# A change to a kernel

A Trainium2 kernel in raw Bass. Each change is traced through the code before it is run; then its result is given, and at the end why.

## The inputs

From the reference program:

~~~python
kernel_name = 'mk_adaln_ffn_d2_seqx_r4_14c0d7'
~~~

The reference program's inputs, by name, type and shape:

~~~text
x: float32 [8, 256, 256]
cond_8: float32 [8, 8]
L0_cond_W_base: float32 [256, 256]
L0_cond_b_base: float32 [256]
L0_cond_As: float32 [8, 16, 256]
L0_cond_Bs: float32 [8, 256, 16]
L0_ffn_ln_g: float32 [256]
L0_ffn_ln_b: float32 [256]
L0_ffn_aw1: float32 [256, 1024]
L0_ffn_ab1: float32 [1024]
L0_ffn_aw2: float32 [1024, 256]
L0_ffn_ab2: float32 [256]
L0_ffn_gate_w: float32 [256, 6]
L0_ffn_gate_b: float32 [6]
L0_ffn_ew1: float32 [6, 256, 512]
L0_ffn_eb1: float32 [6, 512]
L0_ffn_ew2: float32 [6, 512, 256]
L0_ffn_eb2: float32 [6, 256]
L0_ffn_gens: float32 [4, 256, 256]
L0_ffn_gc_w: float32 [512, 1]
L0_ffn_gc_b: float32 [1]
L1_cond_weight: float32 [8, 256, 256]
L1_cond_mask: float32 [256, 256]
L1_cond_bias: float32 [256]
L1_ffn_router_w: float32 [256, 14]
L1_ffn_rms_w: float32 [14, 256]
L1_ffn_w1: float32 [14, 256, 512]
L1_ffn_w2: float32 [14, 512, 256]
L1_ffn_rms_w_s: float32 [2, 256]
L1_ffn_w1_s: float32 [2, 256, 512]
L1_ffn_w2_s: float32 [2, 512, 256]
~~~

## The kernel

This version passes the check below. Parts that the changes do not touch are left out, as marked.

~~~python
import math
from contextlib import ExitStack
import concourse.bass as bass
import numpy as np
from concourse import mybir
F32 = mybir.dt.float32
I32 = mybir.dt.int32
U32 = mybir.dt.uint32
ALU = mybir.AluOpType
ACT = mybir.ActivationFunctionType
AX = mybir.AxisListType
RMAX = bass.bass_isa.ReduceOp.max
P = 128
B, TOK, D = 8, 256, 256
T = B * TOK
NT = T // P
PER_BATCH = TOK // P
KC = D // P
HID = 512
HC = HID // P
UNIT = KC * HID + HC * D
W2_AT = KC * HID
SLOTS = 16
TOPK = 2
BLK = 512
NBLK = T // BLK
GENS = 4
LANES = 16
TBLOCKS = D // LANES
WCHUNK = 1024
RWIDE = (NT * 7, NT * 14)
NWCHUNK = TBLOCKS * D // WCHUNK
GROUP = 4
NGROUPS = NT // GROUP
WARM_UP = 4
DENSE_BEFORE = (0, 2)
EXPERTS = (6, 14)
DENSE_SLOT = (8, 0)
EXPERT_SLOT = (10, 2)
def routed_tiles(n_experts):
    n = (TOPK * T + n_experts * (P - 1)) // P
    return n + n % 2
TILES = tuple(routed_tiles(e) for e in EXPERTS)
_Q = math.sqrt(177.0)
# ... lines 45 to 52 left out
CONSTS = {}
# ... lines 54 to 56 left out
NCONSTS = sum(n for _, n in CONSTS.values())
ROWS = {}
# ... lines 59 to 62 left out
NROWS = sum(n for _, n in ROWS.values())
COLS = {}
# ... lines 65 to 68 left out
NCOLS = sum(n for _, n in COLS.values())
class Step:
    def __init__(self, n, k, i=None):
        self.n, self.k, self.i = n, k, i
    def has(self, lag):
        return self.i is not None or 0 <= self.k - lag < self.n
    def tile(self, lag):
        return self.k - lag + (0 if self.i is None else self.i * 2)
    def slot(self, lag):
        return (self.k - lag) % 2
    def turn(self, lag):
        return (self.k - lag) // 2 + (0 if self.i is None else self.i)
def unrolled(n, lags, step):
    for k in range(n + lags):
        step(Step(n, k))
def pipeline(eng, n, lags, step):
    lead = lags + 2 + lags % 2
    for k in range(lead):
        step(Step(n, k))
    with eng.Fori(0, (n - lead) // 2) as i:
        for k in range(2):
            step(Step(n, lead + k, i))
    for k in range(n, n + lags):
        step(Step(n, k))
class Chain:
    def __init__(self, eng, sem, per):
        self.eng, self.sem, self.per = eng, sem, per
        self.base, self.k = 0, 0
    def start(self, item):
        self.base, self.k = item * self.per, 0
    def did(self, instruction):
        self.k += 1
        assert self.k <= self.per
        instruction.then_inc(self.sem, 1)
    def wait(self):
        self.eng.wait_ge(self.sem, self.base + self.k)
    def then(self, instruction):
        self.did(instruction)
        self.wait()
def after(eng, sem, step, lag, back, per=1):
    if step.i is None and step.k - lag - back < 0:
        return
    eng.wait_ge(sem, (step.tile(lag) - back + 1) * per)
def two_layers(nc, x_rows, x_cols, cond, lora, rows, cols, units0, units1, eb1, eb2, gens, gens_t,
               w1c, mask1c, consts, identity2, out):
    ctx = ExitStack()
    with ctx:
        def sb(name, shape, dt=F32):
            return ctx.enter_context(nc.sbuf_tensor(name, shape, dt))
        def sem(name):
            return ctx.enter_context(nc.semaphore(name))
        queue = [nc.dram_tensor(f"queue{l}", (TILES[l] * P, D), F32, kind="Internal").ap() for l in range(2)]
        answer = [nc.dram_tensor(f"answer{l}", (TILES[l] * P, D), F32, kind="Internal").ap() for l in range(2)]
        wbot_dram = nc.dram_tensor("wbot", (B, D, D), F32, kind="Internal").ap()
        units = sb("units", [P, SLOTS, UNIT])
        z_all = sb("z_all", [P, NT, D])
        znt = sb("znt", [P, KC, T])
        res = sb("res", [P, NT, D])
# ... lines 127 to 137 left out
        top = sb("top", [P, NT, 8])
        top_i = sb("top_i", [P, NT, 8], U32)
        gate_w8 = sb("gate_w8", [P, TOPK, NT])
        pos_i = sb("pos_i", [P, TOPK, NT], I32)
        table = sb("table", [P, 2, max(TILES)], I32)
        small = sb("small", [P, 32])
# ... lines 144 to 152 left out
        def cn(name):
            at, n = CONSTS[name]
            return con[:, at:at + n]
        ident, upper, ones, lane_mask, iota_e, iota_t = (
            cn(n) for n in ("ident", "upper", "ones", "lanes", "iota_e", "iota_t"))
        def r(name):
            at, n = ROWS[name]
            return row[:, at:at + n]
        def cl(name):
            at, n = COLS[name]
            return col[:, at:at + n]
# ... lines 164 to 168 left out
        def cut(at, n):
            return ring[:, at:at + n], at + n
# ... lines 171 to 186 left out
        at = 0
        q_row = z_all[:, NT - 2:NT, :]
        v, at = cut(at, 2 * D)
        q_col = v.rearrange("p (s k t) -> p s k t", s=2, k=KC)
# ... lines 191 to 198 left out
        def mats(slot):
            return units[:, slot, :].rearrange("p (g k c) -> p g k c", g=GENS, k=KC)
        A_, AT_, A2_, TR_, PU_, V_ = (mats(s) for s in range(6))
        weff = units[:, 6:8, :].rearrange("p s n -> p (s n)").rearrange("p (b k o) -> p b k o", b=B, k=KC)
        eb1_sb = units[:, 6:8, :].rearrange("p s n -> p (s n)")[:, 0:EXPERTS[0] * HID]
        eb2_sb = z_all[:, 0:EXPERTS[0], :].rearrange("p e d -> p (e d)")
        wbot = units[:, 14:16, :].rearrange("p s n -> p (s n)").rearrange("p (b k o) -> p b k o", b=B, k=KC)
        cond_w = [weff, wbot]
# ... lines 207 to 223 left out
        for l, (slot, at) in enumerate(((7, EXPERTS[0] * HID - UNIT), (15, 0))):
            scratch.append(units[:, slot, at:at + 6 * RWIDE[l]].rearrange("p (a n) -> p a n", a=6))
        picked = sb("picked", [P, NT, TOPK])
        small_e = sb("small_e", [P, 4, 16])
        ps = [ctx.enter_context(nc.psum_tensor(f"ps{i}", [P, 512], F32)) for i in range(8)]
# ... lines 229 to 236 left out
        s_rows = sem("rows_loaded")
        s_xt = [sem(f"x_cols_loaded{i}") for i in range(NGROUPS)]
        s_x = [sem(f"x_rows_loaded{i}") for i in range(NGROUPS)]
        s_unit1 = [sem(f"unit1_{i}_loaded") for i in range(SLOTS)]
        s_wc = sem("masked_weights_loaded")
# ... lines 242 to 249 left out
        s_norm = sem("norm_steps")
        s_allmax = sem("norm_maximum")
        s_scaled = sem("gens_scaled")
        s_prod = sem("exp_products")
        s_tr = sem("exp_transposes")
        s_poly = sem("exp_polynomial_steps")
        s_low = sem("exp_low_terms")
        s_trc = sem("exp_transposes_copied")
        s_sqp = sem("square_products")
        s_sqc = sem("square_copied")
        s_sqt = sem("square_transposes")
        s_sqtc = sem("square_transposes_copied")
        s_rp = sem("rotation_products")
        s_rc = sem("rotation_copied")
        s_kron = sem("kron_made")
        s_wmul = sem("chunk_masked")
        s_wmm = sem("chunk_product")
        s_wev = sem("chunk_copied")
        s_rms = sem("unit_scaled")
        class Layer:
            pass
        L = []
        for l in range(2):
            y = Layer()
            y.cond_mm = sem(f"cond_product{l}")
            y.stat = sem(f"row_steps{l}")
            y.sq = sem(f"squares_summed{l}")
            y.pow = sem(f"rstd_steps{l}")
            y.norm = sem(f"normalised{l}")
            y.zt = sem(f"z_transposed{l}")
            y.ztc = sem(f"z_transpose_copied{l}")
            y.lg = sem(f"logits_product{l}")
            y.lgc = sem(f"logits_copied{l}")
            y.route = sem(f"route_steps{l}")
            y.expd = sem(f"route_exp{l}")
            y.ranked = sem(f"ranks_copied{l}")
            y.rank = sem(f"rank_products{l}")
            y.scat = [sem(f"rows_scattered{l}_{i}") for i in range(2)]
            y.qload = [sem(f"queue_tile_loaded{l}_{i}") for i in range(2)]
            y.qt = sem(f"queue_transposed{l}")
            y.qtc = sem(f"queue_transpose_copied{l}")
            y.h = sem(f"hidden_product{l}")
            y.hb = sem(f"hidden_biased{l}")
            y.ha = sem(f"hidden_activated{l}")
            y.ht = sem(f"hidden_transposed{l}")
            y.htc = sem(f"hidden_transpose_copied{l}")
            y.o = sem(f"answer_product{l}")
            y.oc = sem(f"answer_copied{l}")
            y.ostore = [sem(f"answer_stored{l}_{i}") for i in range(2)]
            y.gather = [sem(f"answers_gathered{l}_{g}") for g in range(NGROUPS)]
            y.dh = sem(f"dense_hidden_product{l}")
            y.da = sem(f"dense_hidden_activated{l}")
            y.do = sem(f"dense_product{l}")
            y.doc = sem(f"dense_copied{l}")
            L.append(y)
        s_res = sem("residual_added")
        s_dabel = sem("dense_output_steps")
        s_mixa = sem("mix_first")
        s_mix = sem("mix_both")
        s_mt = sem("mix_transposed")
        s_mtc = sem("mix_transpose_copied")
        s_rot = sem("rotated")
        s_dot = sem("gate_dot")
        s_sig = sem("gate_made")
        s_less = sem("mix_less_dense")
        s_x1 = sem("x1_made")
        s_xtr = sem("x1_transposed")
        s_xtc = sem("x1_transpose_copied")
        s_fin = sem("final_steps")
        FINAL_STEPS = 2
        DABEL_STEPS = 3
        ROW_STEPS = (3, 1)
        POW_STEPS = (2, 3)
        ENTRY_LAG = (0, 4)
        ROUTE_STEPS = (32, 37)
        HID_LAG, HT_LAG, OUT_LAG, STORE_LAG = 2, 3, 4, 5
        BOTH_STEP = 7
        SCALE_AT = 5
        EARLY = EXPERTS[0]
        def all_scattered(eng, y):
            eng.wait_ge(y.scat[0], 16 * TOPK * EARLY)
            eng.wait_ge(y.scat[1], 16 * TOPK * (NT - EARLY))
        block = ctx.enter_context(nc.Block())
        @block.sync
        def _(sp):
            sp.dma_start(crep[:, :], cond).then_inc(s_cond, 16)
            sp.dma_start(setup[:, 0:4 * D], lora).then_inc(s_cond, 16)
            sp.dma_start(A_, gens).then_inc(s_gens, 16)
            sp.dma_start(row[:, :], rows).then_inc(s_rows, 16)
            def load_x(g):
                at = slice(g * GROUP, (g + 1) * GROUP)
                sp.dma_start(x_all_t[:, at, :, :].rearrange("p t k j -> p t (k j)"),
                             x_cols[at, :, :].rearrange("t p n -> p t n")).then_inc(s_xt[g], 16)
                sp.dma_start(res[:, at, :], x_rows.rearrange("(t p) d -> p t d", p=P)[:, at, :]).then_inc(s_x[g], 16)
            load_x(0)
            sp.dma_start(con[:, :], consts).then_inc(s_small, 16)
            sp.dma_start(col[:, :], cols).then_inc(s_small, 16)
            for g in range(1, NGROUPS):
                load_x(g)
            sp.dma_start(ident2, identity2).then_inc(s_id2, 16)
            sp.dma_start(AT_, gens_t).then_inc(s_gens_t, 16)
            for s in range(6):
                sp.dma_start(units[:, 8 + s, :], units0[s]).then_inc(s_units0, 16)
            def zero_queue(l):
                sp.dma_start(queue[l].rearrange("(n p) d -> p n d", p=P),
                             zeros.unsqueeze(1).broadcast_to([P, TILES[l], D])).then_inc(s_qzero[l], 16)
            sp.wait_ge(s_zero, 2)
            zero_queue(0)
            sp.wait_ge(L[0].cond_mm, NT)
            for s in range(6, 8):
                sp.dma_start(units[:, 8 + s, :], units0[s]).then_inc(s_units0, 16)
            sp.dma_start(eb1_sb, eb1).then_inc(s_eb, 16)
            zero_queue(1)
            sp.wait_ge(L[0].scat[0], 16 * TOPK * EARLY)
            sp.dma_start(eb2_sb, eb2).then_inc(s_eb, 16)
            def load_masked(q):
                if q == 0:
                    sp.wait_ge(s_rc, 2)
                at = slice(q * WCHUNK, (q + 1) * WCHUNK)
                sp.dma_start(wch[q], w1c[:, at]).then_inc(s_wc, 16)
                sp.dma_start(mch[q], mask1c[:, at]).then_inc(s_wc, 16)
            def routed(l):
                y = L[l]
                all_scattered(sp, y)
                def step(st):
                    if st.has(0):
                        s, t = st.slot(0), st.tile(0)
                        after(sp, y.qt, st, 0, 2)
                        sp.dma_start(q_row[:, s, :], queue[l][bass.ds(t * P, P), :]).then_inc(y.qload[s], 16)
                    if l == 0 and st.i is None and 2 <= st.k < 2 + NWCHUNK:
                        load_masked(st.k - 2)
                    if st.has(STORE_LAG):
                        s, t = st.slot(STORE_LAG), st.tile(STORE_LAG)
                        sp.wait_ge(y.oc, t + 1)
                        sp.dma_start(answer[l][bass.ds(t * P, P), :], q_out[:, s, :]).then_inc(y.ostore[s], 16)
                pipeline(sp, TILES[l], STORE_LAG, step)
            routed(0)
            tb = WCHUNK // D
            for q in range(NWCHUNK):
                sp.wait_ge(s_wev, 2 * q + 2)
                for b in range(B):
                    sp.dma_start(
                        wbot_dram[b].rearrange("(tb tl) o -> tl tb o", tl=LANES)[:, q * tb:(q + 1) * tb, :],
                        mch[q][b * LANES:(b + 1) * LANES, :].rearrange("p (tb o) -> p tb o", tb=tb)
                    ).then_inc(s_wst, 16)
            sp.wait_ge(L[0].o, TILES[0])
            sp.wait_ge(L[0].oc, TILES[0])
            sp.wait_ge(s_wst, 16 * B * NWCHUNK)
            sp.wait_ge(s_rc, 3)
            for s in range(8):
                sp.dma_start(units[:, s, :], units1[s]).then_inc(s_unit1[s], 16)
                if s == 1:
                    for b in range(B):
                        sp.dma_start(wbot[:, b, :, :], wbot_dram[b].rearrange("(k p) o -> p k o", p=P)).then_inc(s_wbot, 16)
            sp.wait_ge(L[0].do, NT)
            for s in (8, 9):
                sp.dma_start(units[:, s, :], units1[s]).then_inc(s_unit1[s], 16)
            sp.wait_ge(s_mix, NT)
            sp.wait_ge(s_x1, NT)
            sp.wait_ge(L[1].cond_mm, NT)
            for s in range(10, SLOTS):
                if s == SLOTS - 1:
                    sp.wait_ge(L[1].route, ROUTE_STEPS[1])
# ... lines 413 to 415 left out
            def store(st):
                if st.has(0):
                    s, t = st.slot(0), st.tile(0)
                    sp.wait_ge(s_fin, (t + 1) * FINAL_STEPS)
                    sp.dma_start(out_v[bass.ds(t, 1), :, :].rearrange("a p d -> (a p) d"),
                                 res[:, bass.ds(t, 1), :].rearrange("p a d -> p (a d)")).then_inc(s_out[s], 16)
            pipeline(sp, NT, 0, store)
            for s in range(2):
                sp.wait_ge(s_out[s], 16 * NT // 2)
        @block.gpsimd
        def _(pool):
            nc.gpsimd.memset(half[:, :], -0.5).then_inc(s_zero, 1)
            pool.wait_ge(s_zero, 2)
            def entry(l):
                y, q = L[l], ENTRY_LAG[l]
                powers = Chain(pool, y.pow, POW_STEPS[l])
                def step(st):
                    if l == 0 and st.k == 0:
                        pool.wait_ge(s_norm, 3)
                        nc.gpsimd.partition_all_reduce(small[:, 1:2], small[:, 0:1], P, RMAX).then_inc(s_allmax, 1)
                    if not st.has(q):
                        return
                    s, t = st.slot(q), st.tile(q)
                    powers.start(t)
                    pool.wait_ge(y.sq, t + 1)
                    after(pool, y.norm, st, q, 2)
                    powers.then(nc.gpsimd.tensor_scalar(var[:, s:s + 1], sq_sum[:, s:s + 1], 1.0 / D,
                                                        (1e-5, 1.1920929e-07)[l], ALU.mult, ALU.add))
                    powers.did(nc.gpsimd.tensor_tensor(rstd[:, s:s + 1], var[:, s:s + 1], half[:, :], ALU.pow))
                    if l == 1:
                        powers.wait()
                        powers.did(nc.gpsimd.tensor_tensor(inv[:, t:t + 1], var[:, s:s + 1], rstd[:, s:s + 1], ALU.mult))
                    if l == 0:
                        pool.wait_ge(s_x[t // GROUP], 16)
                        nc.gpsimd.tensor_tensor(res[:, t, :], c_row[:, s, :], res[:, t, :], ALU.add).then_inc(s_res, 1)
                unrolled(NT, q, step)
            def low_terms():
                pool.wait_ge(s_id2, 16)
                pool.wait_ge(s_poly, 3 * GENS)
                low = Chain(pool, s_low, 3 * GENS)
                for g in range(GENS):
                    a, a2 = (v[:, g, :, :].rearrange("p k c -> p (k c)") for v in (A_, A2_))
                    low.did(nc.gpsimd.tensor_scalar(y2_a2, a2, Y2, None, ALU.mult))
                    low.then(nc.gpsimd.tensor_tensor(a, a, ident2, ALU.add))
                    low.then(nc.gpsimd.tensor_tensor(a, a, y2_a2, ALU.add))
            def scatter(l):
                y = L[l]
                pool.wait_ge(y.route, ROUTE_STEPS[l])
                pool.wait_ge(y.norm, NT)
                pool.wait_ge(s_qzero[l], 16)
                for t in range(NT):
                    for k in range(TOPK):
                        nc.gpsimd.indirect_dma_start(
                            queue[l], bass.IndirectOffsetOnAxis(pos_i[:, k, t:t + 1].bitcast(U32), 0),
                            z_all[:, t, :], None).then_inc(y.scat[t >= EARLY], 16)
            def mask_weights():
                pool.wait_ge(s_rc, 2)
                nc.gpsimd.tensor_tensor(kron.rearrange("p (b t) -> p b t", t=LANES),
                                        lane_mask.unsqueeze(1).broadcast_to([P, B, LANES]),
                                        crep[:, :].unsqueeze(2).broadcast_to([P, B, LANES]), ALU.mult).then_inc(s_kron, 1)
                pool.wait_ge(s_wc, 32 * NWCHUNK)
                for q in range(NWCHUNK):
                    nc.gpsimd.tensor_tensor(wch[q], wch[q], mch[q], ALU.mult).then_inc(s_wmul, 1)
            def gather(l):
                y = L[l]
                for s in range(2):
                    pool.wait_ge(y.ostore[s], 16 * TILES[l] // 2)
                if l == 0:
                    pool.wait_ge(y.oc, TILES[0])
                if l == 1:
                    all_scattered(pool, y)
                for t in range(NT):
                    for k in range(TOPK):
                        to = z_all[:, t, :] if k == 0 else second[:, t, :]
                        nc.gpsimd.indirect_dma_start(
                            to, None, answer[l],
                            bass.IndirectOffsetOnAxis(pos_i[:, k, t:t + 1].bitcast(U32), 0)).then_inc(y.gather[t // GROUP], 16)
            entry(0)
            low_terms()
            scatter(0)
            mask_weights()
            gather(0)
            entry(1)
            scatter(1)
            gather(1)
        @block.scalar
        def _(act):
            def entry(l):
                y, q = L[l], ENTRY_LAG[l]
                def step(st):
                    if st.has(q + 3):
                        t = st.tile(q + 3)
                        act.wait_ge(y.zt, t + 1)
                        nc.scalar.copy(znt[:, :, t * P:(t + 1) * P],
                                       ps[(6, 5)[l]][:, 0:D].rearrange("p (k j) -> p k j", k=KC)).then_inc(y.ztc, 1)
                    if l == 1 and st.has(3):
                        s, t = st.slot(3), st.tile(3)
                        act.wait_ge(s_xtr, t + 1)
                        after(act, y.cond_mm, st, 3, 2)
                        nc.scalar.copy(x_t[:, s, :, :].rearrange("p k t -> p (k t)"), ps[2][:, 0:D]).then_inc(s_xtc, 1)
                    if st.has(q):
                        s, t = st.slot(q), st.tile(q)
                        act.wait_ge(y.stat, t * ROW_STEPS[l] + (2, 1)[l])
                        after(act, y.pow, st, q, 2, POW_STEPS[l])
                        after(act, y.sq, st, q, 1)
                        if l == 0:
                            nc.scalar.activation(act_junk, c_row[:, s, :], ACT.Square, bias=neg_mean[:, s:s + 1],
                                                 accum_out=sq_sum[:, s:s + 1]).then_inc(y.sq, 1)
                        else:
                            nc.scalar.activation(act_junk, c_row[:, s, :], ACT.Square,
                                                 accum_out=sq_sum[:, s:s + 1]).then_inc(y.sq, 1)
                    if l == 1 and st.has(0):
                        s, t = st.slot(0), st.tile(0)
                        act.wait_ge(s_mt, t + 1)
                        after(act, s_rot, st, 0, 2)
                        nc.scalar.copy(m_col[:, s, :, :].rearrange("p k t -> p (k t)"), ps[0][:, 0:D]).then_inc(s_mtc, 1)
                    if l == 1 and st.has(1):
                        s, t = st.slot(1), st.tile(1)
                        act.wait_ge(s_dot, t + 1)
                        after(act, s_x1, st, 1, 2)
                        nc.scalar.activation(gate[:, s:s + 1], rot_dot[:, s:s + 1], ACT.Sigmoid,
                                             bias=abel_dot[:, t:t + 1]).then_inc(s_sig, 1)
                    g, turned = divmod(st.k - SCALE_AT, 2)
                    if l == 0 and 0 <= g < GENS:
                        act.wait_ge(s_norm, 8)
                        if turned:
                            act.wait_ge(s_gens_t, 16)
                        w = (A_, AT_)[turned][:, g, :, :].rearrange("p k c -> p (k c)")
                        nc.scalar.activation(w, w, ACT.Identity, scale=small_i[:, 3:4].bitcast(F32)).then_inc(s_scaled, 1)
                if l == 1:
                    act.wait_ge(L[0].do, NT)
                    act.wait_ge(s_dabel, NT * DABEL_STEPS)
                unrolled(NT, q + 3, step)
            def route_exp(l):
                y = L[l]
                act.wait_ge(y.route, 3)
                e2 = scratch[l][:, 2, 0:NT]
                nc.scalar.activation(e2, e2, ACT.Exp).then_inc(y.expd, 1)
                if l == 1:
                    e = scratch[l][:, 1, 0:NT * EXPERTS[1]]
                    nc.scalar.activation(e, e, ACT.Exp).then_inc(y.expd, 1)
            def ranks(l):
                y = L[l]
                act.wait_ge(y.rank, 2)
                for a, bank in ((4, 7), (5, 6)):
                    n = NT * EXPERTS[l]
                    nc.scalar.copy(scratch[l][:, a, 0:n], ps[bank][:, 0:n]).then_inc(y.ranked, 1)
# ... lines 563 to 575 left out
            def routed(l):
                y = L[l]
                def step(st):
                    if st.has(HID_LAG):
                        s, t = st.slot(HID_LAG), st.tile(HID_LAG)
                        if l == 0:
                            act.wait_ge(y.hb, t + 1)
                            nc.scalar.activation(q_hid[:, s, :], q_hid[:, s, :], ACT.Gelu).then_inc(y.ha, 1)
                        else:
                            act.wait_ge(y.h, t + 1)
                            after(act, y.ht, st, HID_LAG, 2)
                            nc.scalar.activation(q_hid[:, s, :], ps[2 + s][:, :], ACT.Silu).then_inc(y.ha, 1)
                    if l == 0 and st.has(HT_LAG):
                        s, t = st.slot(HT_LAG), st.tile(HT_LAG)
# ... lines 590 to 592 left out
                    if l == 0 and st.has(0):
                        s, t = st.slot(0), st.tile(0)
# ... lines 595 to 600 left out
            def dense(l, blocks, after_routed, between=None):
# ... lines 602 to 605 left out
                def one(i):
                    for c in range(2 * HC):
                        if between and c == 4:
                            between(l)
                        act.wait_ge(y.dh, 2 * HC * i + c + 1)
                        if l == 0:
                            nc.scalar.activation(hid_col[:, c, :], ps[2 + c % 4][:, :], ACT.Gelu,
                                                 bias=ab1[:, c:c + 1]).then_inc(y.da, 1)
                        else:
                            nc.scalar.activation(hid_col[:, c, :], ps[2 + c % 4][:, :], ACT.Silu).then_inc(y.da, 1)
                if len(blocks) == 1:
                    one(blocks[0])
                else:
                    with act.Fori(blocks[0], blocks[-1] + 1) as i:
                        one(i)
# ... lines 621 to 633 left out
        def _(dve):
            V = nc.vector
# ... lines 636 to 653 left out
            def entry(l):
                y, q = L[l], ENTRY_LAG[l]
                stat = Chain(dve, y.stat, ROW_STEPS[l])
                E = EXPERTS[l]
                def step(st):
                    if st.has(q + 2):
                        s, t = st.slot(q + 2), st.tile(q + 2)
                        dve.wait_ge(y.pow, t * POW_STEPS[l] + 2)
                        dve.wait_ge(y.stat, (t + 1) * ROW_STEPS[l])
                        if l == 0:
                            V.scalar_tensor_tensor(z_all[:, t, :], g_row[:, s, :], rstd[:, s:s + 1], r("ln_b"),
                                                   ALU.mult, ALU.add).then_inc(y.norm, 1)
                        else:
                            V.tensor_scalar(z_all[:, t, :], c_row[:, s, :], rstd[:, s:s + 1], None, ALU.mult
                                            ).then_inc(y.norm, 1)
                    if st.has(q + 4):
                        s, t = st.slot(q + 4), st.tile(q + 4)
                        dve.wait_ge(y.lg, t + 1)
                        if l == 0:
                            V.tensor_tensor(logits[:, t, 0:E], ps[7][:, 0:E], r("gate_b")[:, 0:E], ALU.add).then_inc(y.lgc, 1)
                        else:
                            dve.wait_ge(y.pow, (t + 1) * POW_STEPS[1])
                            V.tensor_scalar(logits[:, t, 0:E], ps[6][:, 0:E], inv[:, t:t + 1], None, ALU.mult).then_inc(y.lgc, 1)
                    if l == 1 and st.has(2):
                        s, t = st.slot(2), st.tile(2)
                        dve.wait_ge(s_sig, t + 1)
                        dve.wait_ge(s_less, t + 1)
                        V.scalar_tensor_tensor(res[:, t, :], less[:, s, :], gate[:, s:s + 1], res[:, t, :],
                                               ALU.mult, ALU.add).then_inc(s_x1, 1)
                    if st.has(q):
                        s, t = st.slot(q), st.tile(q)
                        stat.start(t)
                        dve.wait_ge(y.cond_mm, t + 1)
                        after(dve, y.sq, st, q, 2)
                        after(dve, y.norm, st, q, 2)
                        if l == 0:
                            after(dve, s_res, st, q, 2)
                            stat.then(V.scalar_tensor_tensor(c_row[:, s, :], ps[t % 4][:, 0:D], 1.0, r("b_base"),
                                                             ALU.mult, ALU.add, accum_out=row_sum[:, s:s + 1]))
                            stat.then(V.tensor_scalar(neg_mean[:, s:s + 1], row_sum[:, s:s + 1], -1.0 / D, None, ALU.mult))
                            stat.did(V.scalar_tensor_tensor(g_row[:, s, :], c_row[:, s, :], neg_mean[:, s:s + 1], r("ln_g"),
                                                            ALU.add, ALU.mult))
                        else:
                            stat.did(V.tensor_tensor(c_row[:, s, :], ps[3 + s][:, 0:D], r("bias1"), ALU.add))
                    if l == 0 and st.k == SCALE_AT - 2:
                        scaling()
                    if l == 1 and st.has(1):
                        s, t = st.slot(1), st.tile(1)
                        dve.wait_ge(s_rot, t + 1)
                        after(dve, s_sig, st, 1, 2)
                        after(dve, s_dot, st, 1, 1)
                        V.scalar_tensor_tensor(dve_junk, ps[(1, 7)[s]][:, 0:D], 1.0, r("gate_nonabel"),
                                               ALU.mult, ALU.mult, accum_out=rot_dot[:, s:s + 1]).then_inc(s_dot, 1)
                        after(dve, s_x1, st, 1, 2)
                        V.tensor_tensor(less[:, s, :], ps[(1, 7)[s]][:, 0:D], abel[:, t, :], ALU.subtract).then_inc(s_less, 1)
                unrolled(NT, q + 4, step)
            def route(l):
# ... lines 711 to 713 left out
                def te(v):
                    return v.rearrange("p (t e) -> p t e", e=E)
                def et(v):
                    return v.rearrange("p (e t) -> p e t", t=NT)
                both, tot = (scratch[l][:, a, 0:NT * E] for a in range(2))
                first, other = (onehot[:, k, 0:NT * E] for k in range(TOPK))
                cum = scratch[l][:, 3, 0:NT * E]
                e2, den, w_a, w_b = (scratch[l][:, 2, a * NT:(a + 1) * NT] for a in range(4))
                dve.wait_ge(y.lgc, NT)
                wide = 8 if l == 0 else 16
                for t in range(NT):
                    i = V.max(top[:, t, :], logits[:, t, 0:wide])
# ... lines 726 to 731 left out
                ch.then(V.tensor_tensor(e2.unsqueeze(2), top[:, :, 1:2], top[:, :, 0:1], ALU.subtract))
                ch.then(V.tensor_copy(picked[:, :, :], top_i[:, :, 0:TOPK]))
                for k, v in enumerate((first, other)):
                    ch.did(V.tensor_tensor(te(v), iota_e[:, 0:E].unsqueeze(1).broadcast_to([P, NT, E]),
# ... lines 736 to 740 left out
            def queues(l, begun):
# ... lines 742 to 744 left out
                if l == 0:
                    ch.then(V.tensor_scalar(den, e2, 1.0, None, ALU.add))
                    ch.then(V.reciprocal(gate_w8[:, 0, :], den))
                    ch.then(V.tensor_tensor(gate_w8[:, 1, :], e2, gate_w8[:, 0, :], ALU.mult))
                else:
                    ch.then(V.tensor_reduce(den, te(tot), AX.X, ALU.add))
                    ch.then(V.reciprocal(w_a, den))
# ... lines 752 to 774 left out
                for k, v in enumerate((first, other)):
                    ch.then(V.tensor_tensor(te(v), te(v), te(tot), ALU.mult))
                    ch.then(V.tensor_reduce(cum[:, k * NT:(k + 1) * NT], te(v), AX.X, ALU.add))
                    ch.then(V.tensor_copy(pos_i[:, k, :], cum[:, k * NT:(k + 1) * NT]))
                at_or_before = scratch[l][:, 0:3, :].rearrange("p a n -> p (a n)")[:, 0:NQ * E].rearrange("p (q e) -> p q e", e=E)
                ch.then(V.tensor_tensor(at_or_before, iota_t[:, 0:NQ].unsqueeze(2).broadcast_to([P, NQ, E]),
# ... lines 781 to 787 left out
            def norms(half):
                dve.wait_ge(s_gens, 16)
                n = GENS // 2
                V.tensor_reduce(small[:, 4 + half * n * KC:4 + (half + 1) * n * KC],
                                A_[:, half * n:(half + 1) * n].rearrange("p g k c -> p (g k) c"), AX.X, ALU.add,
                                apply_absolute_value=True).then_inc(s_norm, 1)
            def largest_norm():
                dve.wait_ge(s_norm, 2)
                V.tensor_reduce(small[:, 0:1], small[:, 4:4 + GENS * KC], AX.X, ALU.max).then_inc(s_norm, 1)
            def scaling():
                dve.wait_ge(s_allmax, 1)
                n = Chain(dve, s_norm, 16)
                n.start(0)
                n.k = 3
                n.then(V.tensor_scalar(small_i[:, 0:1], small[:, 1:2].bitcast(I32), 23, None, ALU.logical_shift_right))
                n.then(V.tensor_scalar(small_i[:, 1:2], small_i[:, 0:1], -126.0, 1.0, ALU.add, ALU.max))
                n.then(V.tensor_scalar(small_i[:, 1:2], small_i[:, 1:2], 100.0, None, ALU.min))
                n.then(V.tensor_scalar(small_i[:, 2:3], small_i[:, 1:2], -1.0, 127.0, ALU.mult, ALU.add))
                n.then(V.tensor_scalar(small_i[:, 3:4], small_i[:, 2:3], 23, None, ALU.logical_shift_left))
# ... lines 807 to 810 left out
                def m(v, g):
                    return v[:, g, :, :].rearrange("p k c -> p (k c)")
                def stt(o, a, c, b):
                    return V.scalar_tensor_tensor(o, a, c, b, ALU.mult, ALU.add)
# ... lines 815 to 843 left out
            def masked_weights():
                for q in range(NWCHUNK):
                    for a in range(2):
                        dve.wait_ge(s_wmm, 2 * q + a + 1)
                        V.tensor_copy(mch[q][:, a * 512:(a + 1) * 512], ps[2 * q + a][:, :]).then_inc(s_wev, 1)
            def routed(l):
                y = L[l]
                if l == 0:
                    dve.wait_ge(s_eb, 32)
                def step(st):
                    if l == 0 and st.has(HID_LAG):
                        s, t = st.slot(HID_LAG), st.tile(HID_LAG)
                        at = dve.value_load(table[0:1, 1, bass.ds(t, 1)], min_val=0, max_val=(EXPERTS[0] - 1) * D)
                        dve.wait_ge(y.h, t + 1)
                        after(dve, y.ht, st, HID_LAG, 2)
                        V.tensor_tensor(q_hid[:, s, :], ps[2 + s][:, :], eb1_sb[:, bass.ds(at * 2, HID)], ALU.add).then_inc(y.hb, 1)
                    if l == 1 and st.has(HT_LAG):
                        s, t = st.slot(HT_LAG), st.tile(HT_LAG)
                        dve.wait_ge(y.ht, t + 1)
                        after(dve, y.o, st, HT_LAG, 2)
                        V.tensor_copy(q_hidc[:, s, :, :].rearrange("p c t -> p (c t)"), ps[4 + s][:, :]).then_inc(y.htc, 1)
                    if l == 1 and st.has(0):
                        s, t = st.slot(0), st.tile(0)
                        dve.wait_ge(y.qt, t + 1)
                        after(dve, y.h, st, 0, 2)
                        V.tensor_copy(q_col[:, s, :, :].rearrange("p k t -> p (k t)"), ps[s][:, 0:D]).then_inc(y.qtc, 1)
                    if st.has(OUT_LAG):
                        s, t = st.slot(OUT_LAG), st.tile(OUT_LAG)
                        if l == 0:
                            at = dve.value_load(table[0:1, 1, bass.ds(t, 1)], min_val=0, max_val=(EXPERTS[0] - 1) * D)
                        dve.wait_ge(y.o, t + 1)
                        if st.i is not None or st.k - OUT_LAG >= 2:
                            dve.wait_ge(y.ostore[s], 16 * st.turn(OUT_LAG))
                        if l == 0:
                            V.tensor_tensor(q_out[:, s, :], ps[6 + s][:, 0:D], eb2_sb[:, bass.ds(at, D)], ALU.add).then_inc(y.oc, 1)
                        else:
                            V.tensor_copy(q_out[:, s, :], ps[6 + s][:, 0:D]).then_inc(y.oc, 1)
                pipeline(dve, TILES[l], STORE_LAG, step)
            def rotation():
                dve.wait_ge(s_rp, 3)
                V.tensor_copy(rot[:, :, :].rearrange("p k c -> p (k c)"), ps[7][:, :]).then_inc(s_rc, 1)
            def scale_unit(u):
                dve.wait_ge(s_unit1[u], 16)
                for k in range(KC):
                    w = units[:, u, k * HID:(k + 1) * HID]
                    V.tensor_scalar(w, w, rms[:, u, k:k + 1], None, ALU.mult).then_inc(s_rms, 1)
            def add_dense(t):
                dve.wait_ge(L[1].do, t + 1)
                V.tensor_tensor(res[:, t, :], ps[6 + t % 2][:, 0:D], res[:, t, :], ALU.add).then_inc(L[1].doc, 1)
            def mix(t):
                dve.wait_ge(L[0].gather[t // GROUP], 16 * TOPK * GROUP)
                V.tensor_scalar(z_all[:, t, :], z_all[:, t, :], gate_w8[:, 0, t:t + 1], None, ALU.mult).then_inc(s_mixa, 1)
                dve.wait_ge(s_mixa, t + 1)
                V.scalar_tensor_tensor(z_all[:, t, :], second[:, t, :], gate_w8[:, 1, t:t + 1], z_all[:, t, :],
                                       ALU.mult, ALU.add).then_inc(s_mix, 1)
            def dense(l, blocks, scaled):
                y = L[l]
                if blocks[0] == 0:
                    dve.sem_inc(y.doc, 1)
                    dabel = Chain(dve, s_dabel, DABEL_STEPS)
                    if l == 0:
                        dve.wait_ge(s_res, NT)
                for i in blocks:
                    for u in scaled[i - blocks[0]]:
                        scale_unit(u)
                    for t in range(4 * i, 4 * i + 4):
                        if l == 1:
                            add_dense(t)
                            continue
                        dve.wait_ge(y.do, t + 1)
                        V.tensor_tensor(abel[:, t, :], ps[6 + t % 2][:, 0:D], r("ab2"), ALU.add).then_inc(y.doc, 1)
                        dve.wait_ge(y.doc, t + 2)
                        dabel.start(t)
                        dabel.then(V.scalar_tensor_tensor(dense_junk, abel[:, t, :], 1.0, r("gate_abel"),
                                                          ALU.mult, ALU.mult, accum_out=abel_dot[:, t:t + 1]))
                        dabel.did(V.tensor_scalar(abel_dot[:, t:t + 1], abel_dot[:, t:t + 1], r("gate_c")[:, 0:1], None, ALU.add))
                        dabel.did(V.tensor_tensor(res[:, t, :], abel[:, t, :], res[:, t, :], ALU.add))
                        if i >= NBLK // 2:
                            for m in range(2 * (t - NT // 2), 2 * (t - NT // 2) + 2):
                                mix(m)
            def final(tiles):
                fin = Chain(dve, s_fin, FINAL_STEPS)
                for t in tiles:
                    fin.start(t)
                    dve.wait_ge(L[1].gather[t // GROUP], 16 * TOPK * GROUP)
                    dve.wait_ge(L[1].doc, t + 2)
                    fin.then(V.scalar_tensor_tensor(res[:, t, :], z_all[:, t, :], gate_w8[:, 0, t:t + 1],
                                                    res[:, t, :], ALU.mult, ALU.add))
                    fin.did(V.scalar_tensor_tensor(res[:, t, :], second[:, t, :], gate_w8[:, 1, t:t + 1],
                                                   res[:, t, :], ALU.mult, ALU.add))
            prepare()
            largest_norm()
            entry(0)
            exponentials(route(0))
            routed(0)
            rotation()
            masked_weights()
            dense(0, range(NBLK), [(2 * i, 2 * i + 1) for i in range(NBLK)])
            entry(1)
            queues(1, route(1))
            dense(1, range(DENSE_BEFORE[1]), [(8, 9, 10, 11), (12, 13, 14, 15)])
            routed(1)
            for i in range(DENSE_BEFORE[1], NBLK - 1):
                dense(1, [i], [()])
            final(range(0, NT - GROUP))
            for t in range(NT - GROUP, NT):
                add_dense(t)
                final([t])
        @block.tensor
        def _(pe):
            mm = nc.tensor.matmul
            def transpose(to, block):
                return nc.tensor.transpose(to, block, ident)
            def keep_awake(n):
                for _ in range(n):
                    mm(ps[4][:, 0:D], zeros[:, 0:P], zeros, start=True, stop=True)
            def layer0_weights():
                pe.wait_ge(s_zero, 2)
                keep_awake(WARM_UP)
                pe.wait_ge(s_cond, 32)
                for b in range(B):
                    pe.wait_ge(s_bsw, b + 1)
                    if b >= 4:
                        pe.wait_ge(s_weff, b - 3)
                    for k in range(KC):
                        i = mm(ps[b % 4][:, k * D:(k + 1) * D], asT[:, k * P:(k + 1) * P], bsw[:, b, :], start=True, stop=True)
                    i.then_inc(s_weffmm, 1)
            def transpose2(bank, rows2, done):
                for k in range(KC):
                    i = transpose(bank[:, k * P:(k + 1) * P], rows2[:, k * P:(k + 1) * P])
                i.then_inc(done, 1)
            def entry(l):
                y, q = L[l], ENTRY_LAG[l]
                E = EXPERTS[l]
                def step(st):
                    if st.has(q + 4):
                        t = st.tile(q + 4)
                        pe.wait_ge(y.ztc, t + 1)
                        after(pe, y.lgc, st, q + 4, 1)
                        for k in range(KC):
                            i = mm(ps[(7, 6)[l]][:, 0:E], znt[:, k, t * P:(t + 1) * P], router[l][:, k, :],
                                   start=(k == 0), stop=(k == KC - 1))
                        i.then_inc(y.lg, 1)
                    if st.has(q + 3):
                        t = st.tile(q + 3)
                        pe.wait_ge(y.norm, t + 1)
                        after(pe, y.ztc, st, q + 3, 1)
                        transpose2(ps[(6, 5)[l]], z_all[:, t, :], y.zt)
                    if st.has(q):
                        s, t = st.slot(q), st.tile(q)
                        if l == 0:
                            pe.wait_ge(s_xt[t // GROUP], 16)
                            pe.wait_ge(s_weff, B)
                            after(pe, y.stat, st, q, 4, ROW_STEPS[l])
                            bank = ps[t % 4]
                        else:
                            pe.wait_ge(s_xtc, t + 1)
                            after(pe, y.stat, st, q, 2, ROW_STEPS[l])
                            bank = ps[3 + s]
                        for k in range(KC):
                            lhs = x_all_t[:, t, k, :] if l == 0 else x_t[:, s, k, :]
                            i = mm(bank[:, 0:D], lhs, cond_w[l][:, t // PER_BATCH, k, :], start=(k == 0), stop=(k == KC - 1))
                        i.then_inc(y.cond_mm, 1)
                    if l == 0:
                        keep_awake(1)
                    if l == 1 and st.has(3):
                        t = st.tile(3)
                        pe.wait_ge(s_x1, t + 1)
                        after(pe, s_xtc, st, 3, 1)
                        transpose2(ps[2], res[:, t, :], s_xtr)
                    if l == 1 and st.has(1):
                        s, t = st.slot(1), st.tile(1)
                        pe.wait_ge(s_mtc, t + 1)
                        after(pe, s_less, st, 1, 2)
                        for k in range(KC):
                            i = mm(ps[(1, 7)[s]][:, 0:D], m_col[:, s, k, :], rot[:, k, :], start=(k == 0), stop=(k == KC - 1))
                        i.then_inc(s_rot, 1)
                    if l == 1 and st.has(0):
                        t = st.tile(0)
                        pe.wait_ge(s_mix, t + 1)
                        after(pe, s_mtc, st, 0, 1)
                        transpose2(ps[0], z_all[:, t, :], s_mt)
                unrolled(NT, q + 4, step)
            def rank(l):
                y, n = L[l], NT * EXPERTS[l]
                pe.wait_ge(y.route, BOTH_STEP)
                pe.wait_ge(y.lgc, NT)
                both = scratch[l][:, 0, 0:n]
                mm(ps[6][:, 0:n], upper, both, start=True, stop=True).then_inc(y.rank, 1)
                mm(ps[7][:, 0:n], ones, both, start=True, stop=True).then_inc(y.rank, 1)
            def product(bank, xt, y):
                for mc in range(KC):
                    for k in range(KC):
                        i = mm(bank[:, mc * D:(mc + 1) * D], xt[:, k, mc * P:(mc + 1) * P], y[:, k, :],
                               start=(k == 0), stop=(k == KC - 1))
                return i
            def turned(bank, x):
                for k in range(KC):
                    for mc in range(KC):
                        i = transpose(bank[:, k * D + mc * P:k * D + (mc + 1) * P], x[:, mc, k * P:(k + 1) * P])
                return i
# ... lines 1045 to 1079 left out
            def masked_weights():
                pe.wait_ge(s_kron, 1)
                pe.wait_ge(L[0].oc, TILES[0])
                product(ps[7], PU_[:, 0], PU_[:, 1]).then_inc(s_rp, 1)
                for q in range(NWCHUNK):
                    pe.wait_ge(s_wmul, q + 1)
                    for a in range(2):
                        if q == NWCHUNK - 1 and a == 1:
                            pe.wait_ge(s_rc, 3)
                        mm(ps[2 * q + a][:, :], kron, wch[q][:, a * 512:(a + 1) * 512], start=True, stop=True
                           ).then_inc(s_wmm, 1)
                pe.wait_ge(s_wev, 2 * NWCHUNK)
            def routed(l):
                y = L[l]
                top_at = (EXPERT_SLOT[l] + EXPERTS[l] - 1) * UNIT
                def unit_of(t):
                    return pe.value_load(table[0:1, 0, bass.ds(t, 1)], min_val=EXPERT_SLOT[l] * UNIT, max_val=top_at)
                def step(st):
                    if st.has(HID_LAG):
                        s, t = st.slot(HID_LAG), st.tile(HID_LAG)
                        at = unit_of(t)
                        pe.wait_ge(y.qtc, t + 1)
                        after(pe, y.hb if l == 0 else y.ha, st, HID_LAG, 2)
                        for k in range(KC):
                            i = mm(ps[2 + s][:, :], q_col[:, s, k, :], flat[:, bass.ds(at + k * HID, HID)],
                                   start=(k == 0), stop=(k == KC - 1))
                        i.then_inc(y.h, 1)
                    if st.has(HT_LAG):
                        s, t = st.slot(HT_LAG), st.tile(HT_LAG)
# ... lines 1109 to 1113 left out
                    if st.has(0):
                        s, t = st.slot(0), st.tile(0)
# ... lines 1116 to 1118 left out
                    if st.has(OUT_LAG):
                        s, t = st.slot(OUT_LAG), st.tile(OUT_LAG)
# ... lines 1121 to 1125 left out
                        for c in range(HC):
                            i = mm(ps[6 + s][:, 0:D], q_hidc[:, s, c, :], flat[:, bass.ds(at + W2_AT + c * D, D)],
                                   start=(c == 0), stop=(c == HC - 1))
                        i.then_inc(y.o, 1)
                if l == 0:
                    pe.wait_ge(s_units0, 128)
                else:
                    pe.wait_ge(s_rms, SLOTS * KC)
                pipeline(pe, TILES[l], STORE_LAG, step)
                pe.wait_ge(y.oc, TILES[l])
            def dense(l, blocks, between=None):
# ... lines 1137 to 1140 left out
                def one(i):
                    for c in range(2 * HC):
# ... lines 1143 to 1147 left out
                        for k in range(KC):
                            at = k * HID + (c % HC) * P
                            m = mm(ps[2 + c % 4][:, :], units[:, u, at:at + P], znt[:, k, bass.ds(i * BLK, BLK)],
                                   start=(k == 0), stop=(k == KC - 1))
                        m.then_inc(y.dh, 1)
# ... lines 1153 to 1163 left out
                if len(blocks) == 1:
                    one(blocks[0])
                else:
                    with pe.Fori(blocks[0], blocks[-1] + 1) as i:
                        one(i)
# ... lines 1169 to 1184 left out
def constants():
    parts = {"ident": np.eye(P), "upper": np.triu(np.ones((P, P)), 1), "ones": 1.0,
             "lanes": np.arange(P)[:, None] % LANES == np.arange(LANES)[None, :],
             "iota_e": np.arange(16), "iota_t": np.arange(max(TILES))}
    c = np.zeros((P, NCONSTS), np.float32)
    for name, v in parts.items():
        at, n = CONSTS[name]
        c[:, at:at + n] = v
    identity2 = np.zeros((P, KC, D), np.float32)
    for k in range(KC):
        identity2[:, k, k * P:(k + 1) * P] = np.eye(P)
    return c, identity2.reshape(P, KC * D)
def kernel(**inputs):
# ... lines 1198 to 1200 left out
    def chunks(m):
        return m.reshape(-1, P, m.shape[1]).transpose(1, 0, 2).reshape(P, -1)
    def unit(w1, w2):
        return np.concatenate([chunks(w1), chunks(w2)], axis=1)
# ... lines 1205 to 1224 left out
    arrays = {
# ... lines 1226 to 1239 left out
        "mask1c": np.tile(a["L1_cond_mask"].T.reshape(TBLOCKS, LANES, D).transpose(1, 0, 2).reshape(LANES, -1), (B, 1)),
# ... lines 1241 to 1245 left out
    for name, v in arrays.items():
        feeds[f"in_{name}"] = np.ascontiguousarray(v)
        args.append(nc.dram_tensor(f"in_{name}", v.shape, F32, kind="ExternalInput").ap())
    out = nc.dram_tensor("out_rows", (T, D), F32, kind="ExternalOutput").ap()
# ... lines 1250 to 1253 left out
~~~

## The check

Each version is built for the chip and then run in the instruction-level simulator with its race detector on. The run must end, and the outputs must be finite and agree with the reference within bounds. A version can fail by a data race, a semaphore race, a deadlock, NaN or inf, wrong values, a read of memory that it has not written, or a refusal by the build. The simulator fills memory that was never written with NaN and refuses most reads of bytes that still belong to an earlier tile.

## Change 1, to the kernel above

~~~diff
--- before.py
+++ after.py
@@ -296,7 +296,7 @@
             y.o = sem(f"answer_product{l}")
             y.oc = sem(f"answer_copied{l}")
             y.ostore = [sem(f"answer_stored{l}_{i}") for i in range(2)]
-            y.gather = [sem(f"answers_gathered{l}_{g}") for g in range(NGROUPS)]
+            y.gather = [sem(f"answers_gathered{l}_{k}") for k in range(TOPK)]
             y.dh = sem(f"dense_hidden_product{l}")
             y.da = sem(f"dense_hidden_activated{l}")
             y.do = sem(f"dense_product{l}")
@@ -327,8 +327,8 @@
         SCALE_AT = 5
         EARLY = EXPERTS[0]
         def all_scattered(eng, y):
-            eng.wait_ge(y.scat[0], 16 * TOPK * EARLY)
-            eng.wait_ge(y.scat[1], 16 * TOPK * (NT - EARLY))
+            for k in range(TOPK):
+                eng.wait_ge(y.scat[k], 16 * NT)
         block = ctx.enter_context(nc.Block())
         @block.sync
         def _(sp):
@@ -360,7 +360,8 @@
                 sp.dma_start(units[:, 8 + s, :], units0[s]).then_inc(s_units0, 16)
             sp.dma_start(eb1_sb, eb1).then_inc(s_eb, 16)
             zero_queue(1)
-            sp.wait_ge(L[0].scat[0], 16 * TOPK * EARLY)
+            for k in range(TOPK):
+                sp.wait_ge(L[0].scat[k], 16 * EARLY)
             sp.dma_start(eb2_sb, eb2).then_inc(s_eb, 16)
             def load_masked(q):
                 if q == 0:
@@ -465,9 +466,11 @@
                 pool.wait_ge(s_qzero[l], 16)
                 for t in range(NT):
                     for k in range(TOPK):
+                        if t:
+                            pool.wait_ge(y.scat[k], 16 * t)
                         nc.gpsimd.indirect_dma_start(
                             queue[l], bass.IndirectOffsetOnAxis(pos_i[:, k, t:t + 1].bitcast(U32), 0),
-                            z_all[:, t, :], None).then_inc(y.scat[t >= EARLY], 16)
+                            z_all[:, t, :], None).then_inc(y.scat[k], 16)
             def mask_weights():
                 pool.wait_ge(s_rc, 2)
                 nc.gpsimd.tensor_tensor(kron.rearrange("p (b t) -> p b t", t=LANES),
@@ -486,10 +489,12 @@
                     all_scattered(pool, y)
                 for t in range(NT):
                     for k in range(TOPK):
+                        if t:
+                            pool.wait_ge(y.gather[k], 16 * t)
                         to = z_all[:, t, :] if k == 0 else second[:, t, :]
                         nc.gpsimd.indirect_dma_start(
                             to, None, answer[l],
-                            bass.IndirectOffsetOnAxis(pos_i[:, k, t:t + 1].bitcast(U32), 0)).then_inc(y.gather[t // GROUP], 16)
+                            bass.IndirectOffsetOnAxis(pos_i[:, k, t:t + 1].bitcast(U32), 0)).then_inc(y.gather[k], 16)
             entry(0)
             low_terms()
             scatter(0)
@@ -891,7 +896,8 @@
                 dve.wait_ge(L[1].do, t + 1)
                 V.tensor_tensor(res[:, t, :], ps[6 + t % 2][:, 0:D], res[:, t, :], ALU.add).then_inc(L[1].doc, 1)
             def mix(t):
-                dve.wait_ge(L[0].gather[t // GROUP], 16 * TOPK * GROUP)
+                for k in range(TOPK):
+                    dve.wait_ge(L[0].gather[k], 16 * (t + 1))
                 V.tensor_scalar(z_all[:, t, :], z_all[:, t, :], gate_w8[:, 0, t:t + 1], None, ALU.mult).then_inc(s_mixa, 1)
                 dve.wait_ge(s_mixa, t + 1)
                 V.scalar_tensor_tensor(z_all[:, t, :], second[:, t, :], gate_w8[:, 1, t:t + 1], z_all[:, t, :],
@@ -925,7 +931,8 @@
                 fin = Chain(dve, s_fin, FINAL_STEPS)
                 for t in tiles:
                     fin.start(t)
-                    dve.wait_ge(L[1].gather[t // GROUP], 16 * TOPK * GROUP)
+                    for k in range(TOPK):
+                        dve.wait_ge(L[1].gather[k], 16 * (t + 1))
                     dve.wait_ge(L[1].doc, t + 2)
                     fin.then(V.scalar_tensor_tensor(res[:, t, :], z_all[:, t, :], gate_w8[:, 0, t:t + 1],
                                                     res[:, t, :], ALU.mult, ALU.add))
~~~

### Trace

1. Hunks in order.
 - Hunk 1: `y.gather` goes from NGROUPS semaphores per layer to TOPK, with names `answers_gathered{l}_{k}`.
 - Hunk 2: `all_scattered` waits for `16 * NT` on each `scat[k]`.
 - Hunk 3: SP waits for `16 * EARLY` on each `scat[k]` before loading `eb2_sb` (z_all tiles 0 to 5).
 - Hunk 4: `scatter` waits for `16 * t` on `scat[k]` before each DMA after the first, and increments `scat[k]`.
 - Hunk 5: `gather` does the same with `gather[k]`; it writes `z_all[:, t, :]` or `second[:, t, :]`.
 - Hunk 6: `mix` waits for `16 * (t + 1)` on both `gather[k]`.
 - Hunk 7: `final` does the same for layer 1.

2. Constants. T = 8*256 = 2048, NT = 2048/128 = 16, TOPK = 2, GROUP = 4, NGROUPS = 4, EARLY = 6. `y.scat` is built with `for i in range(2)`, so indices 0 and 1 exist for k. `y.gather` has two entries, and each printed use in the after version indexes by k. Four fewer semaphores are allocated over both layers, so the limit on semaphores is not approached any more closely. The new names are distinct, and the loop variable k is local to each function that uses it.

3. Scatter counts. For t=0 both DMAs issue without the new wait. For t=1, k=0 the pool waits for `scat[0] >= 16`, then issues; likewise `scat[1] >= 16` for k=1. Middle trip t=6: wait 96, then issue the seventh DMA on that semaphore. Last trip t=15: wait 240, then issue, reaching 256. Total per semaphore is 16 DMAs * 16 = 256, exactly `16 * NT`. Before, `scat[0]` totalled 192 and `scat[1]` 320; the printed waits on those totals are all replaced.

4. Can partial increments of two DMAs meet one wait? The Trainium skill's DMA page warns that a DMA raises its semaphore from up to 16 engines separately, and that two in flight on one semaphore can satisfy a multiple of 16 before the first has landed. Here `pool.wait_ge(y.scat[k], 16 * t)` stands before DMA t on semaphore k, so DMA t+1 cannot contribute until all 16(t+1) of its predecessors' counts are in. At most one DMA per semaphore is in flight. The value 96 therefore means precisely DMAs 0 to 5 of that k. The same holds for gather: before DMA t the pool sees 16t, so 16(t+1) can come only from DMA t. The k=0 and k=1 DMAs overlap, but on separate semaphores.

5. Could SP write eb2 over rows still being scattered? `eb2_sb = z_all[:, 0:EXPERTS[0], :]` covers tiles 0 to 5. Their readers are the scatter DMAs t=0..5, both k. SP waits for `scat[0] >= 96` and `scat[1] >= 96`; by step 4 each is exactly those six. Tiles 6 and onward still being read are outside the written range. The k loop covers both readers of each tile, so this order is complete.

6. `q_row` is tiles 14 and 15 of z_all. SP's `routed(l)` begins with `all_scattered(sp, y)`, now 256 on both: DMA 15 of each k has landed. The queue rows it reads are complete as well, since all 32 scatters are counted. `gather(1)` writes z_all after `all_scattered(pool, y)`, also 256 on each, so no layer 1 scatter still reads the tile.

7. Scatter destinations: do k=0 and k=1 DMAs in flight together hit one row? They go to `queue[l]` at `pos_i` rows, and the earlier code let more of them overlap. The positions come from the rank computation, partly left out; the change adds only order here and alters no offset.

8. Mix in layer 0. In `dense(0)`, i runs 0..3 and mix runs for i >= 2, t = 8..15, m = 2*(t-8) and the next. For t=8: m=0 waits `gather[0] >= 16` and `gather[1] >= 16`, that is, z_all tile 0 and second tile 0. m=1 waits 32. For t=15, m=15 waits 256 on both. The old wait covered a group of four tiles. Does the narrower wait let mix touch bytes in flight? `mix(t)` reads and writes only `z_all[:, t, :]`, reads `second[:, t, :]` and `gate_w8`; the outstanding gather DMAs write tiles above t. Gather t+1 cannot write tile t.

9. Buffers formerly protected by the group wait: `pos_i` is read by each gather's offsets and rewritten by `queues(1, route(1))` on the vector engine. That comes after `dense(0)`, whose last mix waits for 256 on both k, hence all 32 gathers are complete. SP's load of units 10 onward waits `s_mix >= NT`, again after every gather. PE transposes a z_all tile in `entry(1)` only after `pe.wait_ge(s_mix, t + 1)`, which implies that tile's gathers. The layer 1 norm writes to z_all follow `entry(1)` on the vector engine, after all mixes.

10. Start of the gathers is unchanged: `pool.wait_ge(y.ostore[s], 16 * TILES[l] // 2)`, plus `y.oc` for layer 0, so answer rows are stored and eb2 is no longer read. The first gather per k has no new wait; later ones only start later.

11. Final in layer 1. `final(range(0, NT - GROUP))`: t=0 waits for 16 on both gathers, t=11 for 192. Later, `final([12])` waits 208 and `final([15])` 256. `fin.then` reads `z_all[:, t, :]` and `fin.did` reads `second[:, t, :]`; both are written by the t-th DMA of the respective k, covered by the two waits. The layer 1 gather semaphores differ from layer 0's, so counts start from zero. All gather increments reach 256, the largest value waited for.

12. Deadlock. Do the pool's new waits close a cycle? Each waits on a DMA the pool itself issued one round before, and the DMA needs nothing further. SP, waiting at 96 in `scat`, depends on the pool's scatter(0), which needs route, norm and `s_qzero[0]`. SP issues `zero_queue(0)` earlier, and even `zero_queue(1)` before this wait. Gather(0) depends on answers already stored by SP; the vector engine's mix then waits on it. Pool then enters `entry(1)` after seeing 240 on each; nothing that finishes gather 14 waits for entry(1). No cycle appears.

13. Operands: no instruction's tensor operands are altered, only waits and completion semaphores, with increments of 16 as DMA requires.

14. Left-out lines in route, queues, step and others could name these semaphores; they are untouched and no printed line suggests it. The riskiest new access is the eb2 load over z_all tiles 0 to 5 at an intermediate count; `pool.wait_ge(y.scat[k], 16 * t)` makes 96 exact. The narrower mix wait closes likewise through the chained gathers. The forecast is that the version passes, with slower scatters and gathers.

Verdict before the run: it passes the check (chance of passing: 92 in 100).

### Result

The version passed the check. It also gave the right result on a Trainium2 chip.

## Why change 1 passed

A near version failed with a semaphore race:

~~~text
SemaphoreRace: Pool (I-529) waits for semaphore $176 rows_scattered0_0 >= 16, which can be met by Pool (I-523) (incremented it to 16) and also by Pool (I-526) (incremented it to 32): on hardware the wait may pass after either.
~~~

From that version to this one:

~~~diff
--- before.py
+++ after.py
@@ -297,5 +297,5 @@
             y.oc = sem(f"answer_copied{l}")
             y.ostore = [sem(f"answer_stored{l}_{i}") for i in range(2)]
-            y.gather = [sem(f"answers_gathered{l}_{g}") for g in range(NGROUPS)]
+            y.gather = [sem(f"answers_gathered{l}_{k}") for k in range(TOPK)]
             y.dh = sem(f"dense_hidden_product{l}")
             y.da = sem(f"dense_hidden_activated{l}")
@@ -328,6 +328,6 @@
         EARLY = EXPERTS[0]
         def all_scattered(eng, y):
-            eng.wait_ge(y.scat[0], 16 * TOPK * EARLY)
-            eng.wait_ge(y.scat[1], 16 * TOPK * (NT - EARLY))
+            for k in range(TOPK):
+                eng.wait_ge(y.scat[k], 16 * NT)
         block = ctx.enter_context(nc.Block())
         @block.sync
@@ -361,5 +361,6 @@
             sp.dma_start(eb1_sb, eb1).then_inc(s_eb, 16)
             zero_queue(1)
-            sp.wait_ge(L[0].scat[0], 16 * TOPK * EARLY)
+            for k in range(TOPK):
+                sp.wait_ge(L[0].scat[k], 16 * EARLY)
             sp.dma_start(eb2_sb, eb2).then_inc(s_eb, 16)
             def load_masked(q):
@@ -466,11 +467,9 @@
                 for t in range(NT):
                     for k in range(TOPK):
-                        n = t * TOPK + k
-                        if n >= 2:
-                            b = (n - 2) // TOPK
-                            pool.wait_ge(y.scat[b >= EARLY], 16 * (n - 1 - (TOPK * EARLY if b >= EARLY else 0)))
+                        if t:
+                            pool.wait_ge(y.scat[k], 16 * t)
                         nc.gpsimd.indirect_dma_start(
                             queue[l], bass.IndirectOffsetOnAxis(pos_i[:, k, t:t + 1].bitcast(U32), 0),
-                            z_all[:, t, :], None).then_inc(y.scat[t >= EARLY], 16)
+                            z_all[:, t, :], None).then_inc(y.scat[k], 16)
             def mask_weights():
                 pool.wait_ge(s_rc, 2)
@@ -491,12 +490,10 @@
                 for t in range(NT):
                     for k in range(TOPK):
-                        n = t * TOPK + k
-                        if n >= 2:
-                            b = (n - 2) // TOPK // GROUP
-                            pool.wait_ge(y.gather[b], 16 * (n - 1 - TOPK * GROUP * b))
+                        if t:
+                            pool.wait_ge(y.gather[k], 16 * t)
                         to = z_all[:, t, :] if k == 0 else second[:, t, :]
                         nc.gpsimd.indirect_dma_start(
                             to, None, answer[l],
-                            bass.IndirectOffsetOnAxis(pos_i[:, k, t:t + 1].bitcast(U32), 0)).then_inc(y.gather[t // GROUP], 16)
+                            bass.IndirectOffsetOnAxis(pos_i[:, k, t:t + 1].bitcast(U32), 0)).then_inc(y.gather[k], 16)
             entry(0)
             low_terms()
@@ -900,5 +897,6 @@
                 V.tensor_tensor(res[:, t, :], ps[6 + t % 2][:, 0:D], res[:, t, :], ALU.add).then_inc(L[1].doc, 1)
             def mix(t):
-                dve.wait_ge(L[0].gather[t // GROUP], 16 * TOPK * GROUP)
+                for k in range(TOPK):
+                    dve.wait_ge(L[0].gather[k], 16 * (t + 1))
                 V.tensor_scalar(z_all[:, t, :], z_all[:, t, :], gate_w8[:, 0, t:t + 1], None, ALU.mult).then_inc(s_mixa, 1)
                 dve.wait_ge(s_mixa, t + 1)
@@ -934,5 +932,6 @@
                 for t in tiles:
                     fin.start(t)
-                    dve.wait_ge(L[1].gather[t // GROUP], 16 * TOPK * GROUP)
+                    for k in range(TOPK):
+                        dve.wait_ge(L[1].gather[k], 16 * (t + 1))
                     dve.wait_ge(L[1].doc, t + 2)
                     fin.then(V.scalar_tensor_tensor(res[:, t, :], z_all[:, t, :], gate_w8[:, 0, t:t + 1],
~~~

The place most likely to break was an intermediate wait on a semaphore that counts several indirect DMAs, such as SP's `sp.wait_ge(L[0].scat[k], 16 * EARLY)` before `eb2_sb` overwrites z_all tiles 0 to 5. The deciding rule is on the skill's DMA page: a DMA's 16 increments arrive from engines that finish separately, so with two DMAs in flight on one semaphore, a multiple of 16 that counts only one of them does not say which one landed. The message enforces the same rule.

Here each k has its own semaphore, and `pool.wait_ge(y.scat[k], 16 * t)` stands before DMA t. DMA t+1 on that semaphore cannot issue before 16 * (t + 1) is reached, so every value waited for has one meaning: 96 is DMAs 0 to 5. `gather[k]` works alike, which makes `16 * (t + 1)` in `mix` and `final` exact.

The near version's waits were meant to limit the DMAs in flight to two, but both shared a semaphore: `.then_inc(y.scat[t >= EARLY], 16)`. Its wait at n = 2 asked for 16 * (2 - 1) = 16 on `scat[0]` while n = 0 and n = 1 were both outstanding. The message names that wait, I-529, which I-523 or I-526 can meet. Splitting by k removes the second candidate.

The trace in hindsight. Step 4 decided it: one DMA in flight per semaphore, so each multiple of 16 has one meaning. Steps 5 and 8 carry that to the `eb2_sb` load and to `mix`.

Step 1 holds, and the recounted totals of steps 3 and 11 agree: 16 * 16 = 256 now, 192 and 320 before, 240 at the last trip, 208 for `final([12])`.

Step 7 rested partly on the left-out rank computation. Step 9 placed `queues(1, route(1))` by printed calls, but its body and that of `route` are partly left out. Step 14 guessed that unseen lines do not name these semaphores; the clean run supports this for the simulator. The chip result was also right.

Two statements are wrong, though neither changes the verdict. Step 5 calls the scatter DMAs the readers of z_all tiles 0 to 5, but in `entry(0)` PE's `transpose2` reads those tiles too. The scatters wait for `y.route`, whose steps come after `dve.wait_ge(y.lgc, NT)`, so those transposes are over by then. Step 9 says the layer 1 norm writes follow `entry(1)`; they are inside it, and `entry(1)` comes after the mixes of `dense(0)`.

To carry over. When a change makes waits on intermediate counts of a DMA semaphore, check that each increment such a wait does not count is ordered after the wait or after the increments it counts, as keeping one DMA in flight per semaphore ensures; limiting the total in flight does not ensure this if two share it.
